# A change to a kernel

A Trainium2 kernel in raw Bass. Each change is traced through the code before it is run; then its result is given, and at the end why.

## The inputs

From the reference program:

~~~python
kernel_name = 'mk_lm_tower_d1_tok_ids512_r4_b3e938'
~~~

The reference program's inputs, by name, type and shape:

~~~text
x: int32 [32, 96]
L0_tok_emb: float32 [8000, 128]
L0_tok_Wq: float32 [128, 128]
L0_tok_bq: float32 [128]
L0_tok_Wk: float32 [128, 128]
L0_tok_bk: float32 [128]
L0_tok_Wv: float32 [128, 128]
L0_tok_bv: float32 [128]
L0_tok_attn_scale: float32 [128]
L0_tok_Wo: float32 [128, 128]
L0_tok_bo: float32 [128]
L0_tok_g1: float32 [128]
L0_tok_beta1: float32 [128]
L0_tok_W1: float32 [128, 512]
L0_tok_bf1: float32 [512]
L0_tok_W2: float32 [512, 128]
L0_tok_bf2: float32 [128]
L0_tok_g2: float32 [128]
L0_tok_beta2: float32 [128]
L0_attn_Wq: float32 [1024, 128]
L0_attn_Wk: float32 [1024, 128]
L0_attn_Wv: float32 [1024, 128]
L0_attn_Wo: float32 [128, 1024]
L0_ffn_ln1_g: float32 [128]
L0_ffn_ln1_b: float32 [128]
L0_ffn_Wr: float32 [128, 64]
L0_ffn_codebook: float32 [64, 64]
L0_ffn_W1: float32 [64, 128, 512]
L0_ffn_b1: float32 [64, 512]
L0_ffn_W2: float32 [64, 512, 128]
L0_ffn_b2: float32 [64, 128]
L0_ffn_Ws1: float32 [128, 256]
L0_ffn_bs1: float32 [256]
L0_ffn_Ws2: float32 [256, 128]
L0_ffn_bs2: float32 [128]
L0_ffn_ffln_g: float32 [128]
L0_ffn_ffln_b: float32 [128]
L0_ffn_Wf1: float32 [128, 512]
L0_ffn_bf1: float32 [512]
L0_ffn_Wf2: float32 [512, 128]
L0_ffn_bf2: float32 [128]
~~~

## The kernel

This version passes the check below. Parts that the changes do not touch are left out, as marked.

~~~python
from contextlib import ExitStack
import concourse.bass as bass
import numpy as np
from concourse import mybir
F32 = mybir.dt.float32
I32 = mybir.dt.int32
U32 = mybir.dt.uint32
ACT = mybir.ActivationFunctionType
ALU = mybir.AluOpType
AX = mybir.AxisListType
B, N, D = 32, 96, 128
G = 2
PAIRS = B // G
TN = G * N
T = B * N
VOCAB, DFF, H = 8000, 512, 8
FC = DFF // D
E, DR, TOPK, DSH = 64, 64, 2, 256
# ... lines 19 to 21 left out
MAXT = (T * TOPK - E) // TILE + E + 1
TABN = E * T
QG = N // 32
CROWS = 12
# ... lines 26 to 33 stand in the diff
SCALE = 1.0 / float(D) ** 0.5
TEMP = 0.7
SHARED = 0.25
# ... lines 37 to 40 left out
def program(nc, io, out):
    with ExitStack() as ctx:
        def sb(name, shape, dt=F32):
            return ctx.enter_context(nc.sbuf_tensor(name, shape, dt))
        def ps(name):
            return ctx.enter_context(nc.psum_tensor(name, [128, 512], F32))
        tok_dram = nc.dram_tensor("tok_dram", (TOPK * T, D), F32).ap()
        tab_dram = nc.dram_tensor("tab_dram", (TABN, 1), I32).ap()
# ... lines 49 to 78 left out
        neghalf = sb("neghalf", [N, G])
# ... lines 80 to 86 left out
        res = sb("res", [N, PAIRS, G, D])
# ... lines 88 to 90 left out
        tid_now = sb("tid_now", [N, G * TOPK], I32)
        slot_now = sb("slot_now", [N, G * TOPK], I32)
# ... lines 93 to 97 left out
        vrow = sb("vrow", [N, G, D])
# ... lines 99 to 105 left out
        x1 = sb("x1", [N, G, D])
# ... lines 107 to 112 left out
        x2 = sb("x2", [N, G, D])
        h0 = sb("h0", [N, G, D])
        xa = sb("xa", [N, G, D])
        xaT = sb("xaT", [D, TN])
        gT = sb("gT", [D, H, TN])
        vv = sb("vv", [N, G, H * D])
        pr = sb("pr", [N, G * H, N])
        prT = sb("prT", [N, G * H, N])
# ... lines 121 to 124 left out
        h1 = sb("h1", [N, G, D])
        h1n = sb("h1n", [N, G, D])
        tn = sb("tn", [N, G, D])
        hT = sb("hT", [D, TN])
        rT = sb("rT", [DR, TN])
        lg = sb("lg", [N, G, E])
        top = sb("top", [N, G, 8])
        topi = sb("topi", [N, G, 8], U32)
        topf = sb("topf", [N, G * TOPK])
# ... lines 134 to 136 left out
        wnow = sb("wnow", [N, G, TOPK])
        oh = sb("oh", [N, G, TOPK, E])
        ohs = sb("ohs", [N, G, E])
        cum = sb("cum", [N, E])
        rjunk = sb("rjunk", [N, G * TOPK, E])
        rank = sb("rank", [N, G * TOPK])
        slotf = sb("slotf", [N, G * TOPK])
# ... lines 144 to 149 stand in the diff
        cntf = sb("cntf", [MAXT, E])
        cnti = sb("cnti", [MAXT, E], I32)
        ntf = sb("ntf", [MAXT, E])
        tend = sb("tend", [MAXT, E])
        le = sb("le", [MAXT, E])
        lejunk = sb("lejunk", [MAXT, E])
# ... lines 156 to 169 left out
        er = spread[0:N, :].rearrange("p (a g k d) -> p a g k d", a=PAIRS, g=G, k=TOPK)
        wl = sb("wl", [N, G * TOPK])
# ... lines 172 to 180 left out
        of = sb("of", [N, G, D])
        b_s, b_qk, b_v, b_t, b_y = ps("b_s"), ps("b_qk"), ps("b_v"), ps("b_t"), ps("b_y")
# ... lines 183 to 199 stand in the diff
            "er", "copied", "sh_ps", "sh", "ys", "hm", "rh", "fve", "frstd", "fn", "fT_ps", "fT", "f1",
            "fa", "f2", "of", "out"]}
        s_w, s_i, s_h, s_st = [s["w0"], s["w1"], s["w2"]], [s["i0"], s["i1"], s["i2"]], [s["h0"], s["h1"], s["h2"]], [s["st0"], s["st1"], s["st2"]]
        block = ctx.enter_context(nc.Block())
        def gate(eng, sem, value):
            eng.wait_ge(sem, value)
            eng.sem_inc(s["gate"], 1)
        def turns_less(eng, n):
            at = 2 * MAXT + n
            return eng.value_load(ttab[0:1, at:at + 1], min_val=RING - n, max_val=MAXT // RING - n)
        def big_freed(eng, p, u):
# ... lines 211 to 216 left out
        def emptied(eng, p, u):
            if u in ACT_BIG:
                eng.wait_ge(s["big_a"], p * len(ACT_BIG) + ACT_BIG.index(u) + 1)
            else:
                rest = [x for x in range(BIGS) if x not in ACT_BIG]
                eng.wait_ge(s["big_v"], p * len(rest) + rest.index(u) + 1)
        def filled(eng, p, u, alone=False):
            eng.wait_ge(s["big"], p * BIGS + u + 1)
            if alone:
                eng.sem_inc(s["gate"], 1)
        def pipeline(eng, begin, chunk, post, pre, lead, loop=None):
# ... lines 228 to 231 left out
            def body(p, posts, is_last):
                for c in range(CH):
                    if lead is not None:
                        if c + lead < CH:
                            put(p, c + lead)
                        elif not is_last:
                            put(p + 1, c + lead - CH)
                    sides(p, c, posts, not is_last)
# ... lines 240 to 251 stand in the diff
            for c in range(CH):
                for f in pre.get(c, []):
# ... lines 254 to 275 stand in the diff
                sp.dma_start(dst, src).then_inc(sem, 16)
            load(tok_i[:, :], io["x"], s["ids"])
# ... lines 278 to 285 left out
            for i, n in enumerate(["Wq", "Wk", "Wv", "WoT"]):
                load(raw[:, i, :].rearrange("p (h d) -> p h d", h=H),
                     io["attn_" + n].rearrange("(h k) d -> k h d", h=H), s["late"])
# ... lines 289 to 301 left out
            def store_tokens(p):
                gate(sp, s["tn"], p + 1)
                rows = tok_dram[bass.ds(p * TN * TOPK, TN * TOPK), :]
                for k in range(TOPK):
                    sp.dma_start(rows.rearrange("(g n k) d -> n g k d", g=G, k=TOPK)[:, :, k, :],
                                 tn[:, :, :]).then_inc(s["tn_st"], 16)
# ... lines 308 to 312 left out
            sp.wait_ge(s["scat"], 16 * TOPK * B)
            def load_tile(u, r, again=True):
# ... lines 315 to 319 left out
                sp.dma_start(wbuf[:, r, :], io["wpack"][bass.ds(e, 1), :, :]).then_inc(s_w[r], 16)
                sp.dma_start(b2buf[0:1, r, :], io["L0_ffn_b2"][bass.ds(e, 1), :]).then_inc(s_w[r], 16)
                if again:
                    gate(sp, s_h[r], u * 16)
                sp.dma_start(iall[:, bass.ds(t, 1)], tab_dram[bass.ds(off, TILE), :]).then_inc(s_i[r], 16)
# ... lines 325 to 331 left out
            def load_results(p):
                rows = eo_dram[bass.ds(p * TN * TOPK, TN * TOPK), :]
                sp.dma_start(er[:, bass.ds(p, 1), :, :, :].rearrange("n a g k d -> n (a g) (k d)"),
                             rows.rearrange("(g n k) d -> n g (k d)", g=G, k=TOPK)).then_inc(s["er"], 16)
# ... lines 336 to 346 left out
            sp.wait_ge(s["out"], 16 * PAIRS)
            sp.wait_ge(s["tn_st"], 16 * TOPK * PAIRS)
        @block.gpsimd
        def _(pool):
            pool.memset(sentinel[:, :], TOPK * T).then_inc(s["pool_c"], 1)
            pool.memset(neghalf[:, :], -0.5).then_inc(s["pool_c"], 1)
# ... lines 353 to 363 left out
            def gather_emb(p):
# ... lines 365 to 368 left out
                pool.tensor_copy(ei_now[:, :], eidx[:, bass.ds(p * G, G)]).then_inc(s["ei"], 1)
                gate(pool, s["ei"], p + 1)
                for g in range(G):
                    pool.indirect_dma_start(
                        emb_rows[:, g, :], None, io["L0_tok_emb"],
                        bass.IndirectOffsetOnAxis(ap=ei_now[:, g:g + 1].bitcast(U32), axis=0),
                        bounds_check=VOCAB - 1, oob_is_err=False).then_inc(s["emb"], 16)
            def begin(p):
                pass
            def chunk(p, c):
                if c not in POOL_CHUNKS:
                    return
                if c == POOL_CHUNKS[0]:
                    pool.wait_ge(s["qk_ev"], p + 1)
                if not (isinstance(p, int) and p == 0 and c < TRING):
                    pool.wait_ge(s["score"], p * CH + c - TRING + 1)
# ... lines 385 to 387 left out
                pool.tensor_tensor(
                    tbuf[:, c % TRING, :].rearrange("p (a m n) -> p a m n", a=QG, m=4),
                    qv.unsqueeze(3).to_broadcast([D, QG, 4, N]),
# ... lines 391 to 399 stand in the diff
                pool.tensor_tensor(x1b[:, :, :], x1n[:, :, :],
                                   row["bf2"][:, :].unsqueeze(1).to_broadcast([N, G, D]),
                                   ALU.add).then_inc(s["x1b"], 1)
            def normalise(k):
                def f(p):
                    pool.wait_ge(s["rs2"], 4 * p + k + 1)
                    v = pr[:, 4 * k:4 * k + 4, :]
                    pool.tensor_tensor(v, v, rs2[:, 4 * k:4 * k + 4].unsqueeze(2).to_broadcast([N, 4, N]),
                                       ALU.mult).then_inc(s["pn"], 1)
                return f
            def keep_h(p):
                gate(pool, s["hT"], p + 1)
                pool.tensor_copy(hall[:, bass.ds(p, 1), :], hT[:, :]).then_inc(s["hcopy"], 1)
            def scatter_ids(p):
                if isinstance(p, int) and p == 0:
                    pool.wait_ge(s["tab_init"], 16)
                gate(pool, s["slot"], p + 1)
                if not (isinstance(p, int) and p == 0):
# ... lines 418 to 435 stand in the diff
            def gather_tile(u, r, again=True):
                t = u * RING + r
# ... lines 438 to 440 left out
                pool.tensor_copy(igather[:, r:r + 1], iall[:, bass.ds(t, 1)]).then_inc(s["copied"], 1)
# ... lines 442 to 445 left out
                pool.indirect_dma_start(
                    hrow[r][:, :], None, tok_dram,
                    bass.IndirectOffsetOnAxis(ap=igather[:, r:r + 1].bitcast(U32), axis=0),
                    bounds_check=TOPK * T - 1, oob_is_err=False).then_inc(s_h[r], 16)
            def scatter_tile(u, r, after):
                t = u * RING + r
                gate(pool, s["eo"], t + 1)
                pool.tensor_copy(iscatter[:, r:r + 1], iall[:, bass.ds(t, 1)]).then_inc(s["copied"], 1)
                gate(pool, s["copied"], after + 1)
                pool.indirect_dma_start(
                    eo_dram, bass.IndirectOffsetOnAxis(ap=iscatter[:, r:r + 1].bitcast(U32), axis=0),
                    eo[r][:, :], None, bounds_check=TOPK * T - 1, oob_is_err=False).then_inc(s_st[r], 16)
# ... lines 458 to 466 left out
            def rstd_last(p):
                pool.wait_ge(s["fve"], p + 1)
                pool.tensor_tensor(rstd[:, :], ve[:, :], neghalf[:, :], ALU.pow).then_inc(s["frstd"], 1)
# ... lines 470 to 473 left out
        def _(act):
# ... lines 475 to 478 left out
            def chunk(p, c):
                if c in POOL_CHUNKS:
                    act.wait_ge(s["add_p"], p * len(POOL_CHUNKS) + POOL_CHUNKS.index(c) + 1)
# ... lines 482 to 486 left out
            def xT_copy(p):
                act.wait_ge(s["xs_t"], p + 1)
                act.activation(xT[:, :], p_xT, ACT.Identity).then_inc(s["xT"], 1)
            def exp1(p):
# ... lines 491 to 494 left out
                last.then_inc(s["exp1"], 1)
            def aT_copy(p):
                act.wait_ge(s["aT_ps"], p + 1)
                act.activation(aT[:, :], b_t[:, 0:TN], ACT.Identity).then_inc(s["aT"], 1)
            def x1T_copy(p):
                act.wait_ge(s["x1T_ps"], p + 1)
                act.activation(x1T[:, :], b_t[:, 0:TN], ACT.Identity).then_inc(s["x1T"], 1)
            def relu(p):
# ... lines 503 to 507 left out
            def xaT_copy(p):
                act.wait_ge(s["xaT_ps"], p + 1)
                act.activation(xaT[:, :], b_t[:, 0:TN], ACT.Identity).then_inc(s["xaT"], 1)
            def g_copy(k):
                def f(p):
                    filled(act, p, 2 + k)
                    act.activation(gT[:, 2 * k:2 * k + 2, :].rearrange("p a n -> p (a n)"),
                                   big[(2 + k) % 3][:, 0:2 * TN], ACT.Identity).then_inc(s["big_a"], 1)
                return f
            def vv_copy(k):
                def f(p):
                    filled(act, p, 6 + k)
                    act.activation(vv[:, k // 2, (k % 2) * 512:(k % 2 + 1) * 512],
                                   big[(6 + k) % 3][0:N, :], ACT.Identity).then_inc(s["big_a"], 1)
                return f
            def exp2(k):
                def f(p):
                    act.wait_ge(s["nb2"], 4 * p + k + 1)
                    for j in range(4 * k, 4 * k + 4):
                        last = act.activation(pr[:, j, :], pr[:, j, :], ACT.Exp, bias=nb2[:, j:j + 1],
                                              scale=SCALE, accum_out=es2[:, j:j + 1])
                    last.then_inc(s["exp2"], 1)
                return f
            def prT_copy(k):
                def f(p):
                    filled(act, p, 14 + k)
                    act.activation(prT[:, 4 * k:4 * k + 4, :].rearrange("p a n -> p (a n)"),
                                   big[(14 + k) % 3][0:N, 0:4 * N], ACT.Identity).then_inc(s["big_a"], 1)
                return f
            def hT_affine(p):
                act.wait_ge(s["hT_ps"], p + 1)
                if not (isinstance(p, int) and p == 0):
                    act.wait_ge(s["hcopy"], p)
                act.activation(hT[:, :], b_t[:, 0:TN], ACT.Identity, bias=ln1_b, scale=ln1_g).then_inc(s["hT"], 1)
            def rT_copy(p):
                act.wait_ge(s["rT_ps"], p + 1)
                act.activation(rT[:, :], b_t[0:DR, 0:TN], ACT.Identity).then_inc(s["rT"], 1)
            def gate_exp(p):
# ... lines 546 to 556 stand in the diff
            def silu(u, r):
                t = u * RING + r
# ... lines 559 to 566 left out
            with act.Fori(1, turns) as u:
# ... lines 568 to 590 left out
        def _(dve):
            class Chain:
                count, base, first = 0, None, 0
                def link(self, ins):
                    self.count += 1
                    ins.then_inc(s["chain"], 1)
                def now(self):
                    return self.count if self.base is None else self.base + self.count
                def wait(self):
                    dve.wait_ge(s["chain"], self.now())
                def gate(self):
                    gate(dve, s["chain"], self.now())
                def enter(self, p):
                    self.start, self.first = self.count, p
# ... lines 605 to 623 left out
            def begin(p):
                dve.wait_ge(s["qkv"], p + 1)
                if not (isinstance(p, int) and p == 0):
                    dve.wait_ge(s["add_p"], p * len(POOL_CHUNKS))
                    dve.wait_ge(s["add_v"], p * (CH - len(POOL_CHUNKS)))
                dve.tensor_scalar(qT[:, :], b_qk[:, 0:TN], bq, None, ALU.add)
                dve.tensor_scalar(kT[:, :], b_qk[:, TN:2 * TN], bk, None, ALU.add).then_inc(s["qk_ev"], 1)
                dve.wait_ge(s["qk_ev"], p + 1)
                if isinstance(p, int) and p == 0:
                    v_copy(0)
            def chunk(p, c):
                if c in POOL_CHUNKS:
                    return
                if not (isinstance(p, int) and p == 0 and c < TRING):
                    dve.wait_ge(s["score"], p * CH + c - TRING + 1)
# ... lines 639 to 641 left out
                dve.tensor_tensor(
                    tbuf[:, c % TRING, :].rearrange("p (a m n) -> p a m n", a=QG, m=4),
                    qv.unsqueeze(3).to_broadcast([D, QG, 4, N]),
                    kv.unsqueeze(1).unsqueeze(1).to_broadcast([D, QG, 4, N]), ALU.add).then_inc(s["add_v"], 1)
            def v_copy(p):
                dve.wait_ge(s["qkv"], p + 1)
                dve.tensor_tensor(vrow[:, :, :], p_v, row["bv"][:, :].unsqueeze(1).to_broadcast([N, G, D]),
                                  ALU.add).then_inc(s["v_ev"], 1)
            def next_v(p):
                if not (isinstance(p, int) and p == PAIRS - 1):
                    v_copy(p + 1)
            def x_rows(p):
                dve.wait_ge(s["emb"], 16 * G * (p + 1))
                dve.scalar_tensor_tensor(xs[:, :, :], emb_rows[:, :, :], float(np.float32(D) ** np.float32(0.5)),
                                         pe_rows[:, :].unsqueeze(1).to_broadcast([N, G, D]),
                                         ALU.mult, ALU.add).then_inc(s["xs"], 1)
                dve.wait_ge(s["xs"], p + 1)
                dve.tensor_tensor(res[:, bass.ds(p, 1), :, :].rearrange("p a g d -> p (a g) d"), xs[:, :, :],
                                  row["bo"][:, :].unsqueeze(1).to_broadcast([N, G, D]), ALU.add).then_inc(s["res"], 1)
            def softmax1_max(p):
                dve.wait_ge(s["score"], CH * (p + 1))
                dve.tensor_reduce(nmax[:, :], p_score, AX.X, ALU.max, negate=True).then_inc(s["nmax"], 1)
            def p1T_copy(p):
                dve.wait_ge(s["exp1"], p + 1)
# ... lines 666 to 672 stand in the diff
                ch.gate()
                for g in range(G):
# ... lines 675 to 683 stand in the diff
                return last
            def gamma_beta(gamma, beta, y):
                ch.wait()
                ch.link(dve.tensor_tensor(xg[:, :, :], xn[:, :, :],
                                          row[gamma][:, :].unsqueeze(1).to_broadcast([N, G, D]), ALU.mult))
                ch.wait()
                return dve.tensor_tensor(y[:, :, :], xg[:, :, :],
                                         row[beta][:, :].unsqueeze(1).to_broadcast([N, G, D]), ALU.add)
            def x1_rows(p):
                dve.wait_ge(s["y"], p + 1)
                ch.wait()
                for g in range(G):
                    last = dve.scalar_tensor_tensor(
                        x1[:, g, :], p_y[:, g, :], rsum[:, g:g + 1],
# ... lines 698 to 704 stand in the diff
            def relu(p):
                filled(dve, p, 1)
                for c in range(2, 4):
                    last = dve.tensor_scalar(hid[:, c, :], big[1][:, (c - 2) * TN:(c - 1) * TN], bf1[:, c:c + 1],
                                             0.0, ALU.add, ALU.max)
                last.then_inc(s["big_v"], 1)
            def x2_rows(p):
                dve.wait_ge(s["y2"], p + 1)
# ... lines 713 to 724 stand in the diff
                def f(p):
                    filled(dve, p, 2 + k)
                    dve.tensor_copy(gT[:, 2 * k:2 * k + 2, :].rearrange("p a n -> p (a n)"),
                                    big[(2 + k) % 3][:, 0:2 * TN]).then_inc(s["big_v"], 1)
                return f
            def vv_copy(k):
                def f(p):
                    filled(dve, p, 6 + k)
                    dve.tensor_copy(vv[:, k // 2, (k % 2) * 512:(k % 2 + 1) * 512],
                                    big[(6 + k) % 3][0:N, :]).then_inc(s["big_v"], 1)
                return f
            def mask_max(k):
                def f(p):
                    filled(dve, p, 10 + k, alone=True)
                    for j in range(4):
                        h = 4 * k + j
                        last = dve.tensor_tensor_reduce(
                            pr[:, h, :], big[(10 + k) % 3][0:N, j * N:(j + 1) * N], mask[:, :],
                            1.0, -3.0e38, ALU.add, ALU.max, mx2[:, h:h + 1])
                    last.then_inc(s["big_v"], 1)
                    rest = [x for x in range(BIGS) if x not in ACT_BIG]
                    dve.wait_ge(s["big_v"], p * len(rest) + rest.index(10 + k) + 1)
                    dve.tensor_scalar(nb2[:, 4 * k:4 * k + 4], mx2[:, 4 * k:4 * k + 4], -SCALE, None,
                                      ALU.mult).then_inc(s["nb2"], 1)
                return f
            def inv_sums(k):
                def f(p):
                    dve.wait_ge(s["exp2"], 4 * p + k + 1)
                    dve.reciprocal(rs2[:, 4 * k:4 * k + 4], es2[:, 4 * k:4 * k + 4]).then_inc(s["rs2"], 1)
                return f
            def prT_copy(k):
                def f(p):
                    filled(dve, p, 14 + k)
                    dve.tensor_copy(prT[:, 4 * k:4 * k + 4, :].rearrange("p a n -> p (a n)"),
                                    big[(14 + k) % 3][0:N, 0:4 * N]).then_inc(s["big_v"], 1)
# ... lines 760 to 782 stand in the diff
                ch.link(dve.tensor_copy(lg[:, :, :].rearrange("p g e -> p (g e)"), p_lg))
                ch.gate()
# ... lines 785 to 787 left out
                ch.gate()
                for g in range(G):
# ... lines 790 to 795 stand in the diff
                for g in range(G):
                    for k in range(TOPK):
                        j = g * TOPK + k
                        last = dve.tensor_scalar(oh[:, g, k, :], iota_e[0:N, :], topf[:, j:j + 1], None,
                                                 ALU.is_equal)
# ... lines 801 to 806 stand in the diff
                ch.link(dve.reciprocal(wnow[:, :, 0], egap1[:, :]))
                ch.wait()
                ch.link(dve.tensor_tensor(wnow[:, :, 1], egap[:, :], wnow[:, :, 0], ALU.mult))
                ch.wait()
                dve.tensor_scalar(wts[:, bass.ds(p, 1), :].rearrange("p a j -> p (a j)"),
                                  wnow[:, :, :].rearrange("p g k -> p (g k)"), 1.0, None,
                                  ALU.mult).then_inc(s["res"], 1)
            def ranks(p):
                dve.wait_ge(s["rank_ps"], p + 1)
                for g in range(G):
                    for k in range(TOPK):
                        j = g * TOPK + k
                        last = dve.tensor_tensor_reduce(rjunk[:, j, :], p_rank[:, g, :], oh[:, g, k, :], 1.0, 0.0,
                                                        ALU.mult, ALU.add, rank[:, j:j + 1])
                last.then_inc(s["rank"], 1)
                ch.link(dve.tensor_tensor(cum[:, :], cum[:, :], ohs[:, 0, :], ALU.add))
                ch.wait()
                ch.link(dve.tensor_tensor(cum[:, :], cum[:, :], ohs[:, 1, :], ALU.add))
                ch.wait()
                ch.link(dve.scalar_tensor_tensor(slotf[:, :], topf[:, :], float(T), rank[:, :], ALU.mult, ALU.add))
                ch.wait()
                if not (isinstance(p, int) and p == 0):
                    dve.wait_ge(s["scat"], p * 16 * G * TOPK)
                dve.tensor_scalar(slot_now[:, :], slotf[:, :], 1.0, None, ALU.mult).then_inc(s["slot"], 1)
            def products():
                for i in range(4):
                    dve.wait_ge(s["raw_mm"], i + 1)
                    bank = [big[0], big[1], big[2], b_t][i]
                    dst = (mh if i < 2 else vo)[:, (i % 2) * 512:(i % 2 + 1) * 512]
# ... lines 836 to 850 stand in the diff
            ch.link(dve.tensor_scalar(cnti[:, :], cnti[:, :], TILE.bit_length() - 1, None, ALU.logical_shift_right))
            ch.wait()
# ... lines 853 to 855 left out
            ch.link(dve.tensor_tensor_scan(tend[:, :], cntf[:, :], ntf[:, :], 0.0, ALU.mult, ALU.add))
# ... lines 857 to 859 left out
            ch.link(dve.tensor_reduce(tcol[:, 0:1], le[:, :], AX.X, ALU.add))
            ch.link(dve.tensor_tensor_reduce(lejunk[:, :], le[:, :], ntf[:, :], 1.0, 0.0, ALU.mult, ALU.add,
# ... lines 862 to 884 left out
            dve.tensor_copy(ttab[0:1, :], b_y[0:1, 0:2 * MAXT + 3]).then_inc(s["ttab"], 1)
            dve.wait_ge(s["ttab"], 1)
            turns = turns_less(dve, 0)
            def hb_affine(u, r):
                t = u * RING + r
                dve.wait_ge(s["tr"], t + 1)
                dve.tensor_scalar(hbT[:, r, :], b_t[:, 0:TILE], ln1_g, ln1_b, ALU.mult, ALU.add).then_inc(s["hbT"], 1)
            def eo_copy(u, r, again=True):
# ... lines 893 to 896 left out
                dve.tensor_copy(eo[r][:, :], [b_s, b_qk, b_v][r][:, 0:D]).then_inc(s["eo"], 1)
# ... lines 898 to 916 left out
            def mixture(p):
# ... lines 918 to 942 left out
                dve.tensor_scalar(ve[:, :], mv[:, :, 1], EPS, None, ALU.add).then_inc(s["fve"], 1)
# ... lines 944 to 950 left out
            def f_affine(p):
                dve.wait_ge(s["fT_ps"], p + 1)
                dve.tensor_scalar(fT[:, :], b_v[:, 0:TN], ffln_g, ffln_b, ALU.mult, ALU.add).then_inc(s["fT"], 1)
# ... lines 954 to 959 left out
            def output(p):
# ... lines 961 to 964 left out
                dve.tensor_tensor(of[:, :, :], b_s[0:N, 0:G * D].rearrange("p (g n) -> p g n", g=G),
                                  rh[:, :, :], ALU.add).then_inc(s["of"], 1)
# ... lines 967 to 996 left out
        def _(pe):
# ... lines 998 to 1000 left out
            def chunk(p, c):
                if c == 0:
                    if isinstance(p, int) and p == 0:
                        pe.wait_ge(s["consts"], 1)
                    else:
                        pe.wait_ge(s["exp1"], p)
                pe.wait_ge(s["tanh"], p * CH + c + 1)
# ... lines 1008 to 1015 left out
                last.then_inc(s["score"], 1)
            def xs_turn(p):
# ... lines 1018 to 1023 stand in the diff
            def qkv(p):
# ... lines 1025 to 1032 stand in the diff
                    last = pe.matmul(p_v[:, g, :], xT[:, g * N:(g + 1) * N], wqkv[:, 2, :], start=True, stop=True)
                last.then_inc(s["qkv"], 1)
            def products():
# ... lines 1036 to 1044 left out
            def p1_turn(p):
                if isinstance(p, int) and p == 0:
                    pe.wait_ge(s["raw_ev"], 4)
                pe.wait_ge(s["exp1"], p + 1)
# ... lines 1049 to 1051 left out
            def attend1(p):
                pe.wait_ge(s["p1T"], p + 1)
                pe.wait_ge(s["v_ev"], p + 1)
# ... lines 1055 to 1061 stand in the diff
            def x1_turn(p):
                pe.wait_ge(s["x1n"], p + 1)
# ... lines 1064 to 1066 left out
            def ffn1(p):
# ... lines 1068 to 1075 left out
            def ffn2(p):
                emptied(pe, p, 0)
                emptied(pe, p, 1)
                for g in range(G):
                    for c in range(FC):
                        last = pe.matmul(p_y[:, g, :], hid[:, c, g * N:(g + 1) * N], w2[:, c, :],
                                         start=(c == 0), stop=(c == FC - 1))
                last.then_inc(s["y2"], 1)
            def xa_turn(p):
                pe.wait_ge(s["xa"], p + 1)
# ... lines 1086 to 1106 stand in the diff
                        emptied(pe, p, 4)
                    big_freed(pe, p, 10 + k)
                    g = k // 2
                    for j in range(4):
                        h = (k % 2) * 4 + j
                        last = pe.matmul(big[(10 + k) % 3][0:N, j * N:(j + 1) * N], gT[:, h, g * N:(g + 1) * N],
                                         xaT[:, g * N:(g + 1) * N], start=True, stop=True)
                    last.then_inc(s["big"], 1)
                return f
            def pr_turn(k):
                def f(p):
                    big_freed(pe, p, 14 + k)
                    pe.wait_ge(s["pn"], 4 * p + k + 1)
                    for j in range(4):
                        last = pe.transpose(big[(14 + k) % 3][0:N, j * N:(j + 1) * N], pr[:, 4 * k + j, :],
# ... lines 1122 to 1144 stand in the diff
                last.then_inc(s["lg"], 1)
            def ranks(p):
                pe.wait_ge(s["oh"], p + 1)
                for g in range(G):
                    pe.matmul(p_rank[:, g, :], tri[:, :], ohs[:, g, :], start=True, stop=False)
                    if g == 1:
                        pe.matmul(p_rank[:, g, :], ones[:, 0:N], ohs[:, 0, :], start=False, stop=False)
                    last = pe.matmul(p_rank[:, g, :], ones[:, 0:N], cum[:, :], start=False, stop=True)
# ... lines 1153 to 1166 stand in the diff
            for i in range(2):
                pe.matmul(b_y[0:1, i * MAXT:(i + 1) * MAXT], tinfo[:, i:i + 1], ident[0:MAXT, 0:MAXT],
                          start=True, stop=True)
            for i in range(3):
                last = pe.matmul(b_y[0:1, 2 * MAXT + i:2 * MAXT + i + 1], tinfo[:, 2 + i:3 + i],
# ... lines 1172 to 1175 left out
            def tile_turn(u, r):
                t = u * RING + r
                if not (isinstance(t, int) and t == 0):
# ... lines 1179 to 1329 left out
~~~

## The check

Each version is built for the chip and then run in the instruction-level simulator with its race detector on. The run must end, and the outputs must be finite and agree with the reference within bounds. A version can fail by a data race, a semaphore race, a deadlock, NaN or inf, wrong values, a read of memory that it has not written, or a refusal by the build. The simulator fills memory that was never written with NaN and refuses most reads of bytes that still belong to an earlier tile.

## Change 1, to the kernel above

~~~diff
--- before.py
+++ after.py
@@ -26,8 +26,9 @@
 CPB = N // CROWS
 CH = G * CPB
 CW = CROWS * N
+DEPTH = 3
 TRING = 4
-POOL_CHUNKS = (2, 5, 8, 11, 14)
+POOL_CHUNKS = (1, 6, 9, 10, 13)
 BIGS = 18
 ACT_BIG = (0, 2, 4, 6, 8, 14, 16)
 EPS_TOK, EPS = 1e-6, 1e-5
@@ -144,6 +145,9 @@
         stat = sb("stat", [N, G, 6])
         mv = sb("mv", [N, G, 2])
         ve = sb("ve", [N, G])
+        mv2 = sb("mv2", [N, G, 2])
+        ve2 = sb("ve2", [N, G])
+        rstd3 = sb("rstd3", [N, G])
         rstd = sb("rstd", [N, G])
         vr = sb("vr", [N, G])
         rstd2 = sb("rstd2", [N, G])
@@ -183,17 +187,18 @@
         big = [ps("big0"), ps("big1"), ps("big2")]
         p_score = b_s[0:N, 0:TN].rearrange("p (g n) -> p g n", g=G)
         p_v = b_v[0:N, 0:G * D].rearrange("p (g n) -> p g n", g=G)
+        p_o = p_v
         p_xT = b_v[:, 256:256 + TN]
         p_y = b_y[0:N, 0:G * D].rearrange("p (g n) -> p g n", g=G)
-        p_lg = b_qk[0:N, 0:G * E]
-        p_rank = b_qk[0:N, 128:128 + G * E].rearrange("p (g n) -> p g n", g=G)
+        p_lg = b_y[0:N, 0:G * E]
+        p_rank = b_y[0:N, 128:128 + G * E].rearrange("p (g n) -> p g n", g=G)
         s = {n: ctx.enter_context(nc.semaphore("s_" + n)) for n in [
             "early", "late", "consts", "gate", "raw_mm", "raw_ev", "pool_c", "tab_init", "ids",
             "emb", "xs", "xs_t", "xT", "qkv", "qk_ev", "v_ev", "add_v", "add_p", "tanh", "score",
             "nmax", "exp1", "p1t_ps", "p1T", "aT_ps", "aT", "y", "x1n", "x1b", "x1T_ps", "x1T",
             "big", "big_a", "big_v", "y2", "xa", "xaT_ps", "xaT", "nb2", "exp2", "rs2", "pn",
             "o", "tn", "tn_st", "hT_ps", "hT", "hcopy", "rT_ps", "rT", "lg", "gap", "egap", "oh",
-            "rank_ps", "rank", "slot", "tid", "ei", "scat", "ve", "rstd", "chain", "res",
+            "rank_ps", "rank", "slot", "tid", "ei", "scat", "ve", "rstd", "ve2", "rstd2", "chain", "res",
             "cnt", "tinfo", "trow", "ttab",
             "w0", "w1", "w2", "i0", "i1", "i2", "h0", "h1", "h2", "st0", "st1", "st2",
             "tr", "hbT", "g1", "silu", "g2", "eo",
@@ -240,12 +245,9 @@
                     if lead is None:
                         put(p, c)
             def sides(p, c, posts, has_next):
-                if 2 in posts:
-                    for f in post.get(c + CH, []):
-                        f(p - 2)
-                if 1 in posts:
-                    for f in post.get(c, []):
-                        f(p - 1)
+                for k in sorted(posts, reverse=True):
+                    for f in post.get(c + (k - 1) * CH, []):
+                        f(p - k)
                 if has_next:
                     for f in pre.get(c, []):
                         f(p + 1)
@@ -254,22 +256,21 @@
                     f(0)
             for c in range(lead or 0):
                 put(0, c)
-            body(0, (), False)
-            body(1, (1,), False)
-            body(2, (1, 2), False)
+            every = range(1, DEPTH + 1)
+            for p in range(DEPTH + 1):
+                body(p, range(1, p + 1), False)
             if loop is not None:
-                loop.enter(3)
-            with eng.Fori(3, PAIRS - 1) as p:
+                loop.enter(DEPTH + 1)
+            with eng.Fori(DEPTH + 1, PAIRS - 1) as p:
                 if loop is not None:
                     loop.at(p)
-                body(p, (1, 2), False)
+                body(p, every, False)
             if loop is not None:
                 loop.leave(PAIRS - 1)
-            body(PAIRS - 1, (1, 2), True)
-            for c in range(CH):
-                sides(PAIRS, c, (1, 2), False)
-            for c in range(CH):
-                sides(PAIRS + 1, c, (2,), False)
+            body(PAIRS - 1, every, True)
+            for k in every:
+                for c in range(CH):
+                    sides(PAIRS - 1 + k, c, every[k - 1:], False)
         @block.sync
         def _(sp):
             def load(dst, src, sem):
@@ -391,9 +392,14 @@
                     kv.unsqueeze(1).unsqueeze(1).to_broadcast([D, QG, 4, N]), ALU.add).then_inc(s["add_p"], 1)
             def rstd_of(k):
                 def f(p):
-                    pool.wait_ge(s["ve"], 5 * p + k + 1)
-                    pool.tensor_tensor((rstd2 if k == 4 else rstd)[:, :], ve[:, :], neghalf[:, :],
-                                       ALU.pow).then_inc(s["rstd"], 1)
+                    pool.wait_ge(s["ve"], 3 * p + k + 1)
+                    pool.tensor_tensor(rstd[:, :], ve[:, :], neghalf[:, :], ALU.pow).then_inc(s["rstd"], 1)
+                return f
+            def rstd2_of(k):
+                def f(p):
+                    pool.wait_ge(s["ve2"], 2 * p + k + 1)
+                    pool.tensor_tensor([rstd2, rstd3][k][:, :], ve2[:, :], neghalf[:, :],
+                                       ALU.pow).then_inc(s["rstd2"], 1)
                 return f
             def x1_bias(p):
                 pool.wait_ge(s["x1n"], p + 1)
@@ -418,18 +424,22 @@
                     gate(pool, s["scat"], p * 16 * G * TOPK)
                 pool.tensor_copy(tid_now[:, :], choice[:, bass.ds(p * G * TOPK, G * TOPK)]).then_inc(s["tid"], 1)
                 gate(pool, s["tid"], p + 1)
-                for g in range(G):
-                    for k in range(TOPK):
-                        j = g * TOPK + k
-                        pool.indirect_dma_start(
-                            tab_dram, bass.IndirectOffsetOnAxis(ap=slot_now[:, j:j + 1].bitcast(U32), axis=0),
-                            tid_now[:, j:j + 1], None, bounds_check=TABN - 1,
-                            oob_is_err=False).then_inc(s["scat"], 16)
+                scatter_batch(p, 0)
+            def scatter_batch(p, g):
+                for k in range(TOPK):
+                    j = g * TOPK + k
+                    pool.indirect_dma_start(
+                        tab_dram, bass.IndirectOffsetOnAxis(ap=slot_now[:, j:j + 1].bitcast(U32), axis=0),
+                        tid_now[:, j:j + 1], None, bounds_check=TABN - 1,
+                        oob_is_err=False).then_inc(s["scat"], 16)
+            def scatter_rest(p):
+                scatter_batch(p, 1)
             pipeline(pool, begin, chunk,
-                     {2: [rstd_of(0)], 3: [x1_bias], 5: [rstd_of(1)], 6: [rstd_of(2)],
-                      10: [normalise(0), normalise(1)], 11: [normalise(2), normalise(3)],
-                      13: [rstd_of(3)], 14: [rstd_of(4)], 15: [keep_h], 18: [scatter_ids]},
-                     {0: [gather_emb]}, 3)
+                     {3: [rstd_of(0)], 4: [x1_bias], 7: [rstd_of(1)], 8: [rstd_of(2)],
+                      17: [normalise(0)], 18: [normalise(1)], 19: [normalise(2)], 20: [normalise(3)],
+                      24: [rstd2_of(0)], 25: [rstd2_of(1)], 28: [keep_h], 37: [scatter_ids],
+                      44: [scatter_rest]},
+                     {6: [gather_emb]}, 3)
             pool.wait_ge(s["ttab"], 1)
             turns = turns_less(pool, 0)
             pool.wait_ge(s["tn_st"], 16 * TOPK * PAIRS)
@@ -546,11 +556,11 @@
                 act.wait_ge(s["gap"], p + 1)
                 act.activation(egap[:, :], gap[:, :], ACT.Exp, scale=1.0 / TEMP).then_inc(s["egap"], 1)
             pipeline(act, begin, chunk,
-                     {0: [exp1], 1: [aT_copy], 3: [x1T_copy], 4: [relu], 7: [xaT_copy],
-                      8: [g_copy(0), g_copy(2)], 9: [vv_copy(0), vv_copy(2)],
-                      10: [exp2(0), exp2(1)], 11: [exp2(2), exp2(3)], 12: [prT_copy(0), prT_copy(2)],
-                      15: [hT_affine, rT_copy], 16: [gate_exp]},
-                     {5: [xT_copy]}, 1)
+                     {0: [exp1], 2: [aT_copy], 5: [x1T_copy], 6: [relu], 10: [xaT_copy],
+                      11: [g_copy(0)], 12: [g_copy(2)], 13: [vv_copy(0)], 14: [vv_copy(2)],
+                      16: [exp2(0)], 17: [exp2(1)], 18: [prT_copy(0), exp2(2)], 19: [exp2(3)],
+                      20: [prT_copy(2)], 27: [hT_affine], 28: [rT_copy], 30: [gate_exp]},
+                     {10: [xT_copy]}, 1)
             act.preload_act_table(ACT.Silu)
             act.wait_ge(s["ttab"], 1)
             turns = turns_less(act, 0)
@@ -666,7 +676,7 @@
                 ch.link(dve.reciprocal(rsum[:, :], esum[:, :]))
                 dve.wait_ge(s["p1t_ps"], p + 1)
                 dve.tensor_copy(p1T[:, :, :].rearrange("p g n -> p (g n)"), b_t[0:N, 0:TN]).then_inc(s["p1T"], 1)
-            def ln_stats(p, k, x, eps):
+            def ln_stats(x, eps, mv=mv, ve=ve, done="ve"):
                 for g in range(G):
                     last = dve.bn_stats(stat[:, g, :], x[:, g, :])
                 ch.link(last)
@@ -675,9 +685,9 @@
                     last = dve.bn_aggr(mv[:, g, :], stat[:, g, :])
                 ch.link(last)
                 ch.wait()
-                dve.tensor_scalar(ve[:, :], mv[:, :, 1], eps, None, ALU.add).then_inc(s["ve"], 1)
+                dve.tensor_scalar(ve[:, :], mv[:, :, 1], eps, None, ALU.add).then_inc(s[done], 1)
             def ln_apply(p, k, x, y):
-                dve.wait_ge(s["rstd"], 5 * p + k + 1)
+                dve.wait_ge(s["rstd"], 3 * p + k + 1)
                 for g in range(G):
                     last = dve.tensor_scalar(y[:, g, :], x[:, g, :], mv[:, g, 0:1], rstd[:, g:g + 1],
                                              ALU.subtract, ALU.mult)
@@ -698,7 +708,7 @@
                         res[:, bass.ds(p, 1), g, :].rearrange("p a d -> p (a d)"), ALU.mult, ALU.add)
                 ch.link(last)
                 ch.wait()
-                ln_stats(p, 0, x1, EPS_TOK)
+                ln_stats(x1, EPS_TOK)
             def x1_norm(p):
                 ch.link(ln_apply(p, 0, x1, xn))
                 gamma_beta("g1", "beta1", x1n).then_inc(s["x1n"], 1)
@@ -713,12 +723,12 @@
                 dve.wait_ge(s["x1b"], p + 1)
                 ch.link(dve.tensor_tensor(x2[:, :, :], p_y, x1b[:, :, :], ALU.add))
                 ch.wait()
-                ln_stats(p, 1, x2, EPS_TOK)
+                ln_stats(x2, EPS_TOK)
             def x2_norm(p):
                 ch.link(ln_apply(p, 1, x2, xn))
                 ch.link(gamma_beta("g2", "beta2", h0))
                 ch.wait()
-                ln_stats(p, 2, h0, EPS)
+                ln_stats(h0, EPS)
             def xa_norm(p):
                 ln_apply(p, 2, h0, xa).then_inc(s["xa"], 1)
             def g_copy(k):
@@ -760,23 +770,28 @@
                 return f
             def h1_rows(p):
                 dve.wait_ge(s["o"], p + 1)
-                ch.link(dve.tensor_tensor(h1[:, :, :], p_y, h0[:, :, :], ALU.add))
-                ch.wait()
-                ln_stats(p, 3, h1, EPS)
+                ch.link(dve.tensor_tensor(h1[:, :, :], p_o, h0[:, :, :], ALU.add))
+                ch.wait()
+                ln_stats(h1, EPS, mv2, ve2, "ve2")
             def h1_norm(p):
-                ch.link(ln_apply(p, 3, h1, h1n))
-                ch.link(dve.tensor_tensor(vr[:, :], mv[:, :, 1], rstd[:, :], ALU.mult))
-                ch.wait()
-                ch.link(dve.tensor_tensor(vr[:, :], vr[:, :], rstd[:, :], ALU.mult))
-                ch.wait()
-                dve.tensor_scalar(ve[:, :], vr[:, :], EPS, None, ALU.add).then_inc(s["ve"], 1)
+                dve.wait_ge(s["rstd2"], 2 * p + 1)
+                for g in range(G):
+                    last = dve.tensor_scalar(h1n[:, g, :], h1[:, g, :], mv2[:, g, 0:1], rstd2[:, g:g + 1],
+                                             ALU.subtract, ALU.mult)
+                ch.link(last)
+                ch.link(dve.tensor_tensor(vr[:, :], mv2[:, :, 1], rstd2[:, :], ALU.mult))
+                ch.wait()
+                ch.link(dve.tensor_tensor(vr[:, :], vr[:, :], rstd2[:, :], ALU.mult))
+                ch.wait()
+                dve.tensor_scalar(ve2[:, :], vr[:, :], EPS, None, ALU.add).then_inc(s["ve2"], 1)
                 dve.tensor_tensor(res[:, bass.ds(p, 1), :, :].rearrange("p a g d -> p (a g) d"),
                                   h1[:, :, :], h1n[:, :, :], ALU.add).then_inc(s["res"], 1)
-                dve.wait_ge(s["rstd"], 5 * p + 5)
+            def tn_rows(p):
+                dve.wait_ge(s["rstd2"], 2 * p + 2)
                 if not (isinstance(p, int) and p == 0):
                     dve.wait_ge(s["tn_st"], 16 * TOPK * p)
                 for g in range(G):
-                    last = dve.tensor_scalar(tn[:, g, :], h1n[:, g, :], rstd2[:, g:g + 1], None, ALU.mult)
+                    last = dve.tensor_scalar(tn[:, g, :], h1n[:, g, :], rstd3[:, g:g + 1], None, ALU.mult)
                 last.then_inc(s["tn"], 1)
             def route(p):
                 dve.wait_ge(s["lg"], p + 1)
@@ -790,6 +805,7 @@
                     last = dve.max_index(topi[:, g, :], top[:, g, :], lg[:, g, :])
                 ch.link(last)
                 dve.tensor_tensor(gap[:, :], top[:, :, 1], top[:, :, 0], ALU.subtract).then_inc(s["gap"], 1)
+            def one_hot(p):
                 ch.wait()
                 ch.link(dve.tensor_copy(topf[:, :].rearrange("p (g k) -> p g k", g=G), topi[:, :, 0:TOPK]))
                 ch.wait()
@@ -801,6 +817,7 @@
                 ch.link(last)
                 ch.wait()
                 dve.tensor_tensor(ohs[:, :, :], oh[:, :, 0, :], oh[:, :, 1, :], ALU.add).then_inc(s["oh"], 1)
+            def gate_weights(p):
                 dve.wait_ge(s["egap"], p + 1)
                 ch.link(dve.tensor_scalar(egap1[:, :], egap[:, :], 1.0, None, ALU.add))
                 ch.wait()
@@ -836,15 +853,17 @@
                     dve.tensor_copy(dst, bank[:, :]).then_inc(s["raw_ev"], 1)
             def pre_or_products(p):
                 x_rows(p)
-                if isinstance(p, int) and p == 0:
+                if isinstance(p, int) and p == 1:
                     products()
             pipeline(dve, begin, chunk,
-                     {0: [softmax1_max], 1: [p1T_copy], 2: [x1_rows, next_v], 3: [x1_norm], 4: [relu],
-                      5: [x2_rows], 6: [x2_norm], 7: [xa_norm], 8: [g_copy(1), g_copy(3)],
-                      9: [vv_copy(1), vv_copy(3)], 10: [mask_max(0), mask_max(1), inv_sums(0), inv_sums(1)],
-                      11: [mask_max(2), mask_max(3), inv_sums(2), inv_sums(3)],
-                      12: [prT_copy(1), prT_copy(3)], 13: [h1_rows], 14: [h1_norm], 16: [route], 17: [ranks]},
-                     {5: [pre_or_products]}, 2, ch)
+                     {0: [softmax1_max], 1: [p1T_copy], 2: [next_v], 3: [x1_rows], 4: [x1_norm], 6: [relu],
+                      7: [x2_rows], 8: [x2_norm], 9: [xa_norm], 11: [g_copy(1)], 12: [g_copy(3)],
+                      13: [vv_copy(1)], 14: [vv_copy(3)], 15: [mask_max(0)], 16: [mask_max(1)],
+                      17: [inv_sums(0), mask_max(2)], 18: [inv_sums(1), mask_max(3)],
+                      19: [inv_sums(2), prT_copy(1)], 20: [inv_sums(3)], 21: [prT_copy(3)],
+                      24: [h1_rows], 25: [h1_norm], 26: [tn_rows], 29: [route], 30: [one_hot],
+                      31: [gate_weights, ranks]},
+                     {9: [pre_or_products]}, 2, ch)
             dve.wait_ge(s["cnt"], 1)
             ch.link(dve.tensor_scalar(cnti[:, :], b_t[0:MAXT, 0:E], float(TILE - 1), None, ALU.add))
             ch.wait()
@@ -1018,6 +1037,8 @@
                 pe.wait_ge(s["xs"], p + 1)
                 if not (isinstance(p, int) and p == 0):
                     pe.wait_ge(s["v_ev"], p)
+                if not (isinstance(p, int) and p < 3):
+                    pe.wait_ge(s["ve2"], 2 * p - 5)
                 for g in range(G):
                     last = pe.transpose(p_xT[:, g * N:(g + 1) * N], xs[:, g, :], ident[0:N, 0:N])
                 last.then_inc(s["xs_t"], 1)
@@ -1025,8 +1046,6 @@
                 pe.wait_ge(s["xT"], p + 1)
                 if not (isinstance(p, int) and p == 0):
                     pe.wait_ge(s["qk_ev"], p)
-                if not (isinstance(p, int) and p < 3):
-                    pe.wait_ge(s["rank"], p - 2)
                 for i in range(2):
                     pe.matmul(b_qk[:, i * TN:(i + 1) * TN], wqkv[:, i, :], xT[:, :], start=True, stop=True)
                 for g in range(G):
@@ -1055,7 +1074,10 @@
                 for g in range(G):
                     last = pe.matmul(b_t[:, g * N:(g + 1) * N], vrow[:, g, :], p1T[:, g, :], start=True, stop=True)
                 last.then_inc(s["aT_ps"], 1)
+            def project1(p):
                 pe.wait_ge(s["aT"], p + 1)
+                if not (isinstance(p, int) and p < 2):
+                    pe.wait_ge(s["rank"], p - 1)
                 for g in range(G):
                     last = pe.matmul(p_y[:, g, :], aT[:, g * N:(g + 1) * N], wo[:, :], start=True, stop=True)
                 last.then_inc(s["y"], 1)
@@ -1086,21 +1108,23 @@
                 for g in range(G):
                     last = pe.transpose(b_t[:, g * N:(g + 1) * N], xa[:, g, :], ident[0:N, 0:N])
                 last.then_inc(s["xaT_ps"], 1)
-            def heads_g(p):
-                pe.wait_ge(s["xaT"], p + 1)
-                for k in range(4):
+            def heads_g(k):
+                def f(p):
+                    pe.wait_ge(s["xaT"], p + 1)
                     big_freed(pe, p, 2 + k)
                     for j in range(2):
                         h = 2 * k + j
                         last = pe.matmul(big[(2 + k) % 3][:, j * TN:(j + 1) * TN], mh[:, h * D:(h + 1) * D],
                                          xaT[:, :], start=True, stop=True)
                     last.then_inc(s["big"], 1)
-            def heads_v(p):
-                for k in range(4):
+                return f
+            def heads_v(k):
+                def f(p):
                     big_freed(pe, p, 6 + k)
                     g = k // 2
                     pe.matmul(big[(6 + k) % 3][0:N, :], xaT[:, g * N:(g + 1) * N],
                               vo[:, (k % 2) * 512:(k % 2 + 1) * 512], start=True, stop=True).then_inc(s["big"], 1)
+                return f
             def scores(k):
                 def f(p):
                     if k == 0:
@@ -1122,23 +1146,30 @@
                                             ident[0:N, 0:N])
                     last.then_inc(s["big"], 1)
                 return f
-            def attend2(p):
-                for u in (16, 17):
-                    emptied(pe, p, u)
-                for g in range(G):
-                    for h in range(H):
-                        last = pe.matmul(p_y[:, g, :], prT[:, g * H + h, :], vv[:, g, h * D:(h + 1) * D],
+            def attend2(k):
+                def f(p):
+                    if k == 0:
+                        pe.wait_ge(s["v_ev"], min(p + 3, PAIRS) if isinstance(p, int) else p + 3)
+                    emptied(pe, p, 14 + k)
+                    g = k // 2
+                    for h in range((k % 2) * 4, (k % 2) * 4 + 4):
+                        last = pe.matmul(p_o[:, g, :], prT[:, g * H + h, :], vv[:, g, h * D:(h + 1) * D],
                                          start=(h == 0), stop=(h == H - 1))
-                last.then_inc(s["o"], 1)
-            def router(p):
+                    if k == 3:
+                        last.then_inc(s["o"], 1)
+                return f
+            def tn_turn(p):
                 pe.wait_ge(s["tn"], p + 1)
+                pe.wait_ge(s["xaT"], min(p + 2, PAIRS) if isinstance(p, int) else p + 2)
                 for g in range(G):
                     last = pe.transpose(b_t[:, g * N:(g + 1) * N], tn[:, g, :], ident[0:N, 0:N])
                 last.then_inc(s["hT_ps"], 1)
+            def router(p):
                 pe.wait_ge(s["hT"], p + 1)
                 pe.matmul(b_t[0:DR, 0:TN], wr[:, :], hT[:, :], start=True, stop=True).then_inc(s["rT_ps"], 1)
+            def logits(p):
                 pe.wait_ge(s["rT"], p + 1)
-                pe.wait_ge(s["qk_ev"], min(p + 3, PAIRS) if isinstance(p, int) else p + 3)
+                pe.wait_ge(s["ve"], 3 * min(p + 1, PAIRS - 1) + 2 if isinstance(p, int) else 3 * p + 5)
                 for g in range(G):
                     last = pe.matmul(p_lg[:, g * E:(g + 1) * E], rT[:, g * N:(g + 1) * N], cbT[:, :],
                                      start=True, stop=True)
@@ -1153,14 +1184,17 @@
                 last.then_inc(s["rank_ps"], 1)
             def pre_turn(p):
                 xs_turn(p)
-                if isinstance(p, int) and p == 0:
+                if isinstance(p, int) and p == 1:
                     products()
             pipeline(pe, begin, chunk,
-                     {0: [p1_turn], 1: [attend1], 3: [x1_turn], 4: [ffn1], 5: [ffn2], 7: [xa_turn],
-                      8: [heads_g], 9: [heads_v], 10: [scores(0), scores(1)], 11: [scores(2), scores(3)],
-                      12: [pr_turn(0), pr_turn(1), pr_turn(2), pr_turn(3)], 13: [attend2], 15: [router],
-                      17: [ranks]},
-                     {5: [pre_turn], 6: [qkv]}, None)
+                     {1: [p1_turn], 2: [attend1], 3: [project1], 5: [x1_turn], 6: [ffn1], 7: [ffn2],
+                      10: [xa_turn], 11: [heads_g(0), heads_g(1)], 12: [heads_g(2), heads_g(3)],
+                      13: [heads_v(0), heads_v(1)], 14: [heads_v(2), heads_v(3)], 15: [scores(0)],
+                      16: [scores(1)], 17: [scores(2)], 18: [scores(3), pr_turn(0)],
+                      19: [pr_turn(1), attend2(0)], 20: [pr_turn(2), attend2(1)],
+                      21: [pr_turn(3), attend2(2)], 22: [attend2(3)], 27: [tn_turn], 28: [router],
+                      29: [logits], 31: [ranks]},
+                     {10: [pre_turn], 11: [qkv]}, None)
             pe.wait_ge(s["slot"], PAIRS)
             pe.matmul(b_t[0:MAXT, 0:E], ones[:, 0:MAXT], cum[:, :], start=True, stop=True).then_inc(s["cnt"], 1)
             pe.wait_ge(s["tinfo"], 1)
~~~

### Trace

1. The hunks, in order.
- Constants: `DEPTH = 3`; `POOL_CHUNKS = (1, 6, 9, 10, 13)`.
- SBUF: adds `mv2`, `ve2`, `rstd3`.
- PSUM: `p_o = p_v` (bank b_v); `p_lg` and `p_rank` move from b_qk to b_y. Semaphores `ve2` and `rstd2` are added.
- `sides` and the drivers handle three trailing pairs. Prologue bodies are 0..3, the loop runs 4..14, then body 15, then the tail.
- Pool: `rstd_of` counts 3 per pair, `rstd2_of` counts 2, the scatter is split in two, and a new slot table is used.
- ACT: new slot table.
- DVE: `ln_stats` takes buffers, `ln_apply` counts by 3, `h1_norm` is split from `tn_rows`, `route` is split in three, `products` moves to p == 1. In the slot table `next_v` is at 2 and `x1_rows` at 3.
- PE: `xs_turn` waits `ve2`, `qkv` loses its `rank` wait, `attend1` is split from `project1`, and heads and `attend2` are split per k. `attend2`, `tn_turn` and `logits` get new waits, and there is a new slot table.

2. Driver. CPB = 96/12 = 8 and CH = 16. Slot s of pair q runs in iteration q + 1 + s//16 at c = s%16. The largest slot is 44, so three trailing pairs are enough. Tail k=1 calls `sides(16, c, (1,2,3))`, giving pairs 15, 14, 13. k=2 gives 15 and 14 from slots 16 up; k=3 gives 15 from slots 32 up. Every slot of every pair runs once. Within one c the older pair goes first, because of `sorted(posts, reverse=True)`.

3. Does the pool/DVE split of the adds still count correctly? POOL_CHUNKS still has 5 entries, and both `add_p` and `add_v` are indexed through `len(POOL_CHUNKS)`. The DVE keeps chunks 0,2,3,4,5,7,8,11,12,14,15, which is 11 = CH − 5.

4. The b_v bank. In iteration p, `v_copy(p)` reads p_v (next_v of pair p−1, c=2). `attend2(0)` of pair p−2 runs at c=3 and waits `v_ev` ≥ (p−2)+3 = p+1, which is exactly `v_copy(p)`. `h1_rows(p-2)` reads p_o at c=8. `xs_turn(p+1)` at c=10 waits `ve2` ≥ 2(p+1)−5 = 2(p−2)+1, the increment after that read. For p+1 = 3 the value is 1, from `h1_rows(0)` in iteration 2. In the tail `min(p + 3, PAIRS)` caps at 16, which the last v_copy reaches. The bank is ordered.

5. The b_y bank. `project1(q)` runs in iteration q+1 at c=3 and waits `rank` ≥ q−1, meaning ranks(q−2), which ran in iteration q at c=15. `logits(q)` runs in iteration q+2 at c=13 and waits `ve` ≥ 3(q+1)+2, which follows the p_y read of `x2_rows(q+1)` at c=7. The last pair waits 3·15+2 = 47 of 48, also reachable. b_qk holds no router data now, so the removed `rank` wait in `qkv` protected nothing that remains.

6. b_t and the router. `tn_turn(q)` in iteration q+2 at c=11 waits `xaT` ≥ q+2; the ACT `xaT_copy(q+1)` is at c=10 of that iteration. PE issued `xa_turn(q+1)` at c=10. No cycle forms here.

7. h0: `x2_norm(q+1)` writes it in iteration q+2 at c=8, and `h1_rows(q)` reads it there too. The older pair goes first, and its chained waits complete the read before the later write.

8. slot_now: `ranks(q)` in iteration q+2 at c=15 waits `scat` ≥ 64q. `scatter_rest(q-1)` is at slot 44, iteration q+2, c=12, so the count is reachable and covers all four reads. The pool does not wait on anything from `ranks(q)` before then.

9. products at p == 1: DVE enters at c=9 of iteration 0 after issuing chunk 11, and PE enters at c=10 after chunk 9. PE's chunks up to 9 need adds that are already issued, so this does not hang. `p1_turn(0)` in iteration 1 waits `raw_ev` ≥ 4.

10. vrow. Writer: `v_copy`, with `dve.wait_ge(s["qkv"], p + 1)` and then a write of `vrow[:, :, :]`. Reader: PE `attend1`, `pe.matmul(..., vrow[:, g, :], p1T[:, g, :])`. The buffer is single. Before the change slot 2 read `[x1_rows, next_v]`, and `x1_rows` begins with `dve.wait_ge(s["y"], p + 1)`, which follows attend1's matmuls through aT and the projection. Now slot 2 is `[next_v]` alone and `x1_rows` is at 3. What holds the write back now?

11. Iteration 1, by hand. DVE at c=1: chunk(1,3), then `p1T_copy(0)`, which raises `p1T` to 1. DVE at c=2: chunk(1,4) waits `score` ≥ 16+4−4+1 = 17, that is PE chunk(1,0). Then `next_v(0)` = `v_copy(1)` waits `qkv` ≥ 2, met by `qkv(1)` at c=11 of iteration 0. It writes vrow. PE at c=1: `p1_turn(0)`, then chunk(1,1), which waits tanh. PE at c=2: `attend1(0)` waits `p1T` ≥ 1 and `v_ev` ≥ 1, then reads vrow. Neither DVE wait covers attend1(0): score 17 is before it on PE, and qkv 2 is earlier still.

12. Could an older pair's work order it in a middle trip, p = 6? DVE at c=2 first runs `inv_sums(1)` and `mask_max(3)` of pair 4. mask_max waits for PE's `scores(3)`, which PE issues at slot 18, before `attend1(5)` at slot 2 of the same c. So `big` also precedes the read. chunk(6,4) waits score 97, from chunk(6,0). Chunk(6,2), which PE issues after attend1, is only awaited by DVE for chunk(6,6) or later. The chain waits inside DVE concern DVE alone. Both functions' waits are printed, so no hidden line sits between them. The `v_ev` wait in attend1 is a lower bound and does not stop pair p's value from being there.

13. Consequence: the write of V for pair p and attend1's read for pair p−1 are unordered across two engines. The engines run in parallel and, as the Trainium skill's architecture overview says, only semaphores order them. If the write comes first, attend1 multiplies with the wrong pair's V.

14. Remaining places. `rstd3` is written by `rstd2_of(1)` and read by `tn_rows` after `rstd2` ≥ 2p+2. `ve2` is rewritten in h1_norm after `rstd2` ≥ 2p+1, so its read has finished. The new operands are small SBUF fp32 tiles, legal for both engines. The emb_rows guard in `gather_emb` is left out and gets no verdict.

15. Forecast: counts and space look sound and no cycle was found. The earliest fault is the vrow write-after-read in iteration 1, present in every iteration that follows. The race detector should report it whatever the timing, before any value comparison.

Verdict before the run: it fails with a data race (chance of passing: 5 in 100).

### Result

The version failed with a data race.

~~~text
RaceCondition: Single-core race (core 0)
READ(vrow) without proper synchronization with prior op WRITE(vrow) which is DVE instruction #38, but this READ is only synchronized with DVE instructions through #36.
Prior Instruction I-1914 : DVE TensorTensor wait:S[s_qkv]>=2 out=[dt.float32@vrow_set:[[256, 96], [1, 256]]] in=[dt.float32@b_v_set:[[512, 96], [1, 256]], dt.float32@row_bv_set:[[128, 96], [0, 2], [1, 128]]] op=AluOpType.add  update:S[s_v_ev]++1
Current Instruction I-3945 :  PE Matmult wait:S[s_v_ev]>=1 out=[dt.float32@b_t_set:[[512, 128], [1, 96]]] in=[dt.float32@p1T_set:[[192, 96], [1, 96]], dt.float32@vrow_set:[[256, 96], [1, 128]]] start_tensor_calc=True stop_tensor_calc=True tile_size=(128, 128) tile_position=(0, 0) 
~~~

## Trying a fix

Steps 10 to 13 found this fault. The write waiting `s_qkv`>=2 is `v_copy(1)`, called by `next_v(0)`; the read waiting `s_v_ev`>=1 is `attend1(0)`. The write needs `aT_ps` first; putting `next_v` behind `x1_rows` would deadlock with `attend2(0)`, issued before `project1`.

~~~diff
--- before.py
+++ after.py
@@ -660,4 +660,5 @@
             def next_v(p):
                 if not (isinstance(p, int) and p == PAIRS - 1):
+                    dve.wait_ge(s["aT_ps"], p + 1)
                     v_copy(p + 1)
             def x_rows(p):
~~~

`attend1(p)` raises `aT_ps` to p + 1 with its last read of `vrow`, so the overwrite now follows both reads. The new risk is a cycle: PE reaches `attend1` after `scores(3)` and `pr_turn(0)`, whose DVE and Pool inputs are issued before `next_v`, and `attend2(0)` comes one slot later, so none appears. A second fault hidden by the first, likely in left-out guards, remains the main risk. Chance of passing: 85 in 100.

The patched version passed the check.

The pass bears out the cause in the simulator, though the patched version was not run on a chip. The wait cures the fault: the write of `vrow` is now ordered behind its last read. It gives up the overlap of the next V copy with `attend1` and holds the DVE work queued behind it; a second `vrow` buffer could keep that overlap. The deadlock named for the other order was not run. The argument against a cycle rests in part on `big_freed`, which `scores` and `pr_turn` call and whose body is left out; for that part the pass is the only evidence.

## Why change 1 failed

The deciding rule is in the code: a wait with ≥ does not stop a later value, so the reader's `v_ev` wait cannot hold off the next write. Before the change the `y` wait in `x1_rows`, ahead of `next_v` in one slot, did so. The Trainium skill's TensorE page says matmuls complete in program order, so one increment covers both reads. On a chip only semaphores order the engines, so a run would be exposed to wrong values (not run).

The trace in hindsight. The forecast was right. Steps 10 and 11 decided it.

Step 12 is loose in one detail: "only awaited by DVE for chunk(6,6) or later". Chunk 6 is in `POOL_CHUNKS`, so DVE skips it; its first add that covers PE's chunk (6,2) is chunk (6,7), with `score` ≥ 96 + 7 − 4 + 1 = 100. The conclusion stands.

The patched version adds one wait and passes, which supports steps 4 to 9 on the banks, `h0`, `slot_now` and `products`, in the simulator only. The `emb_rows` guard left open in step 14 raised no failure there either.

To carry over. When a pipeline table is re-slotted and a function is separated from its slot neighbour, list the waits the neighbour supplied. For each single buffer that another engine rewrites for the next pair, look for a wait that orders the write, directly or through a chain of waits, after the last read of the old pair, since the reader's own ≥ wait does not give one.
